# A change to a kernel

A Trainium2 kernel in raw Bass. Each change is traced through the code before it is run; then its result is given, and at the end why.

## The inputs

The reference program's inputs, by name, type and shape:

~~~text
x: float32 [8, 512, 512]
ctx_1024: float32 [8, 512, 512]
g_xattn: float32 [2]
g_ffn: float32 [2]
L0_xattn_W_Q: float32 [512, 512]
L0_xattn_b_Q: float32 [512]
L0_xattn_W_K: float32 [512, 512]
L0_xattn_b_K: float32 [512]
L0_xattn_W_V: float32 [512, 512]
L0_xattn_b_V: float32 [512]
L0_xattn_W_O: float32 [512, 512]
L0_xattn_b_O: float32 [512]
L0_ffn_w_gate: float32 [2048, 512]
L0_ffn_w_up: float32 [2048, 512]
L0_ffn_w_down: float32 [512, 2048]
L1_ffn_weight: float32 [512, 512]
L1_ffn_bias: float32 [512]
L1_ffn_delta_w: float32 [512, 16]
L1_ffn_delta_act: float32 [1]
~~~

## The kernel

This version passes the check below. Parts that the changes do not touch are left out, as marked.

~~~python
import concourse.bass as bass
import concourse.mybir as mybir
import math
from contextlib import ExitStack
F32, F32R, BF16 = mybir.dt.float32, mybir.dt.float32r, mybir.dt.bfloat16
ALU = mybir.AluOpType
ACT = mybir.ActivationFunctionType
AX = mybir.AxisListType
P = 128
EPS = 1e-5
ROUND = 12582912.0
class Clock:
    def __init__(self, period, batches):
        self.period, self.batches, self.steps = period, batches, []
    def add(self, time, rank, name, *args):
        self.steps.append((time, rank, name, args))
    def order(self, late={}):
        placed = []
        for n, (time, rank, name, args) in enumerate(self.steps):
            time += late.get(name, 0)
            placed.append((time % self.period, rank, n, -(time // self.period), name, args))
        return [(shift, name, args) for _, _, _, shift, name, args in sorted(placed)]
    def unrolled(self, engine, window, late={}):
        order = self.order(late)
        shifts = [shift for shift, _, _ in order]
        for it in range(-max(shifts), self.batches - min(shifts)):
            for shift, name, args in order:
                if 0 <= it + shift < self.batches:
                    window(it, shift, name, args)
    def run(self, engine, window, late={}):
        order = self.order(late)
        shifts = [shift for shift, _, _ in order]
        def emit(it):
            for shift, name, args in order:
                if not isinstance(it, int) or 0 <= it + shift < self.batches:
                    window(it, shift, name, args)
# ... lines 37 to 39 left out
        for it in range(-max(shifts), lo):
# ... lines 41 to 44 left out
        for it in range(hi, self.batches - min(shifts)):
            emit(it)
def run_chain(engine, one, two, three, joins, after_one=None, after_two=None):
    def emit(ck, order, window, it):
        for shift, name, args in order:
            if not isinstance(it, int) or 0 <= it + shift < ck.batches:
                window(it, shift, name, args)
    def timed(ck, late, order, its, origin, scale, window):
        when = {(name, args): time + late.get(name, 0) for time, _, name, args in ck.steps}
        return [(origin + scale * ((it + shift) * ck.period + when[name, args]), window, it, shift, name, args)
                for it in its for shift, name, args in order if 0 <= it + shift < ck.batches]
    def merge(*parts):
        for _, window, it, shift, name, args in sorted((entry for part in parts for entry in part), key=lambda entry: entry[0]):
            window(it, shift, name, args)
    def plan(ck, late):
        order = ck.order(late)
        shifts = [shift for shift, _, _ in order]
        lo = max(1, -min(shifts))
        return order, -max(shifts), lo, max(lo, ck.batches - max(shifts)), ck.batches - min(shifts)
# ... lines 64 to 82 left out
    for it in range(hi3, end3):
        emit(ck3, order3, window3, it)
PASSED = {}
def count_from(begun, engine, sem, it, shift, per_batch, count, unit=1):
# ... lines 87 to 98 left out
def wait_count(engine, sem, *args):
    count_from(0, engine, sem, *args)
def sync_wait(sp, held, *args):
    wait_count(sp, *args)
    sp.sem_inc(held, 1)
class Turns:
    def __init__(self, banks, users, batches, read_out):
        self.banks, self.users, self.batches, self.read_out = banks, users, batches, read_out
        self.turn = {key: n for n, (_, key) in enumerate(users)}
        assert len(users) % len(banks) == 0
    def bank(self, *key):
        return self.banks[self.turn[key] % len(self.banks)]
    def wait_free(self, engine, it, *key):
        n, back = self.turn[key] - len(self.banks), 0
        while back <= 3:
            while n < 0:
                n, back = n + len(self.users), back + 1
            shift, who = self.users[n]
            if not isinstance(it, int) or 0 <= it - back + shift < self.batches:
                self.read_out(engine, it, shift - back, who)
                return
            n -= len(self.banks)
def attention_steps(nc, ctx, NB, x, ctx_in, w_q, b_q, w_k, b_k, w_v, b_v, spill, attn_t, ctx_t, ffn_w, w_o, b_o, weight, delta_w,
                    delta_act, g_xattn, g_ffn, w1_code, code_t):
    S, D = x.shape[1], x.shape[2]
    DH = 32
    T, C, G, J = S // P, D // P, D // P, P // DH
    SCALE = float(DH) ** -0.5
    HI, LO = 0, 1
    Q, K = 0, 1
    STAGE = 4
    PASSES = [(HI, HI), (LO, HI), (HI, LO)]
    CH = 4
    UNITS = 3 * CH
    BL = 32
    NBL = D // BL
    N = ffn_w[0].shape[0]
    EXP_BITS = 0x7F800000
    FP4_MAX, TINY, BETA, RANGE, LN2, QMAX = 6.0, 1e-30, 4.0, 0.5, 0.6931471805599453, 127.0
    I32 = mybir.dt.int32
    SUM_FIRST, QSTEPS = 1, 6 + 6 * C
    CODE_IN = {n: k for k, n in enumerate((14, 15, 16, 17, 19, 20, 21, 23, 24, 25, 27, 28))}
    def k0(name, shape, dt=F32):
        return ctx.enter_context(nc.sbuf_tensor("k0_" + name, shape, dt))
    def k1(name, shape, dt=F32):
        return ctx.enter_context(nc.sbuf_tensor("k1_" + name, shape, dt))
    def here():
        return -(-nc.sbuf_base // 32) * 32
# ... lines 147 to 155 left out
    wo = k0("wo", [P, C, 2, D], F32R)
# ... lines 157 to 161 left out
    def blocks(ap):
        return ap.rearrange("p (b n) -> p b n", n=BL)
    def spread(ap, count):
        return ap.unsqueeze(2).broadcast_to([P, count, BL])
    def sb(name, shape, dt):
        place[name] = here()
        return ctx.enter_context(nc.sbuf_tensor("a_" + name, shape, dt))
    def pb(name):
        return ctx.enter_context(nc.psum_tensor("a_" + name, [P, 512], F32))
    def sem(name):
        return ctx.enter_context(nc.semaphore("a_" + name))
# ... lines 173 to 176 left out
    def staged(n, cols):
        return probs[:, n].rearrange("p a b -> p (a b)").rearrange("p (c e) -> p c e", c=C)[:, :, cols]
    SPLIT_AT = (1, 2, 2 + C, 2 + 2 * C, 3 + 2 * C)
    def pieces(n, h, cols):
        to, src = w["qkv"[n]][:, :, h, cols], staged(n, cols)
        if n == 2:
            return [(to, src)]
        to, src = to.rearrange("p c (g r j) -> p c g r j", r=DH, j=J), src.rearrange("p c (g j r) -> p c g r j", r=DH, j=J)
        if cols.stop == P:
            return [(to[:, :, 0], src[:, :, 0])]
        return [(to[:, c], src[:, c]) for c in range(C)]
    stage = sb("stage", [P, STAGE, D], F32)
    wsum = sb("wsum", [P, 2048], F32)
# ... lines 190 to 212 left out
    def unit(k):
        per = wsrc[k // CH].shape[1] // CH
        return per, wsrc[k // CH][:, k % CH * per:(k % CH + 1) * per, :]
# ... lines 216 to 218 left out
    pvb, den = pb("pvb"), pb("den")
# ... lines 220 to 227 left out
    v_full, v_done = sem("v_full"), sem("v_done")
    mt_full, mt_done = sem("mt_full"), sem("mt_done")
    mx_full, mx_done = sem("mx_full"), sem("mx_done")
    s_full, exp_done = sem("s_full"), sem("exp_done")
# ... lines 232 to 241 left out
    wo_loaded, wo_hi, wo_lo, bo_loaded, bo_done = (sem(n) for n in ("wo_loaded", "wo_hi", "wo_lo", "bo_loaded", "bo_done"))
    ct_stored = sem("ct_stored")
# ... lines 244 to 247 left out
    U, BURST, PERIOD = 8, 128, 160
    def slot(n):
        return PERIOD * (n // 16) + U * (n % 16)
    def ahead(n):
        return round(slot(int(n // 1)) + (n % 1) * U) - 3 * PERIOD
    at = dict(load=(-860, -850, -740, -730), ln1=(-827, -822, -667, -662), norm=(-796, -786, -636, -626), tload=6, spill=20, act_norm=3, act_turn=4, dve_turn=8,
              act_qk=6, dve_qk=11, act_v=8, dve_max=5, act_exp=5, mt=-46, mrow=8, act_mt=3, acc=12, pv=7, den=28,
              recip=34, recip_step=16, norm_out=98, bias=108, store=118, pool_ln=9)
# ... lines 256 to 258 left out
    DIRECT = (0, K)
    K_FIRST = 30
    STORE_CT = (50, 57.5)
    ck = Clock(G * PERIOD, NB)
    for i in range(T):
        ck.add(at["load"][i], 9, "load", i)
        ck.add(at["ln1"][i], 8, "ln1", i)
        ck.add(at["norm"][i], 8, "norm", i)
        ck.add(ahead(tx_at[i]), 1, "t", i)
        ck.add(ahead(tx_at[i]) + at["tload"], 9, "load", T + i)
        ck.add(ahead(tc_at[i]), 1, "t", T + i)
        for c in range(C):
            ck.add(round(7.4 * (i * C + c)), 2, "v", i, c)
    for n, slot_n in enumerate(STORE_CT):
        ck.add(ahead(slot_n), 9, "ctstore", n)
    for g in range(G):
        base = g * PERIOD
        for side in (Q, K):
            for c in range(C):
                ck.add(ahead(qk_at[g, side] + 1.15 * c), 3, "qk", g, side, c)
                if (g, side) == (1, K):
                    ck.add(ahead(K_FIRST) + c, 3, "qk_first", g, side, c)
            ck.add(ahead(qk_at[g, side] + 1.15 * (C - 1)) + at["spill"], 9, "spill", g, side)
            ck.add(ahead(fill_at[g, side]), 9, "fill", g, side)
        for i in range(T * J):
            ck.add(slot(16 * g - 19 + i), 4, "max", g, i)
            ck.add(base + i * U, 5, "score", g, i)
            if i >= J:
                ck.add(base + i * U + at["acc"], 7, "acc", g, i // J, i % J)
        ck.add(base + at["mt"], 0, "mt", g)
        ck.add(base + at["mt"] + at["mrow"], 9, "mrow", g)
        for k in range(T):
            ck.add(base + BURST + k * at["pv"], 6, "pv", g, k)
        ck.add(base + BURST + at["den"], 6, "den", g)
        for q in range(T):
            ck.add(base + BURST + at["recip"] + q * at["recip_step"], 7, "recip", g, q)
            if g == G - 1:
                ck.add(base + BURST + at["den"] + 4 + 2 * q, 7, "recip_last", g, q)
        for rank, name in ((8, "norm_out"), (8, "bias"), (9, "store")):
            ck.add(base + BURST + at[name], rank, name, g)
            if g == G - 1:
                ck.add(base + BURST + at["den"] + dict(norm_out=14, bias=20, store=26)[name], rank, name + "_last", g)
    for g in range(G):
        base = g * PERIOD
        ck.add(base + BURST + 26, 9, "uload", g + 1, "sum")
        ck.add(base + {1: 50, 2: -36}.get(g, 38), 9, "uload", g, "code")
        ck.add(base + BURST + 2, 9, "sum", g, 0)
        ck.add(base + BURST + 10, 9, "sum", g, 1)
        ck.add(base + BURST + 2, 9, "uround", g, 0)
        ck.add(base + BURST + 10, 9, "uround", g, 1)
        ck.add(base + BURST + 12, 9, "uclip", g, 0)
        ck.add(base + BURST + 20, 9, "uclip", g, 1)
        ck.add(base + BURST + 29, 9, "ucode", g)
        ck.add(base + BURST + 44, 9, "ustore", g)
    ck.add(PERIOD + BURST + at["den"], 9, "wscale")
    ck.add(PERIOD + 60, 9, "woload")
    ck.add(PERIOD + BURST + 2, 9, "wohigh")
    ck.add(PERIOD + BURST + 20, 9, "wolow")
    for k, tick in enumerate((74, 88, 112, BURST + 14)):
        ck.add((G - 1) * PERIOD + tick, 6, "pv_last", G - 1, k)
    for k, tick in enumerate((5, 35, 125, 150, 178, 206, 234, 290, 318, 346, 374, 402)):
        ck.add(tick, 9, "uturn", k // CH, k % CH)
    ck.add(60, 9, "boload")
    ck.add(110, 9, "boscale")
    def read_out(pe, it, shift, who):
        kind, n = who[0], who[1]
        if kind == "t":
            wait_count(pe, t_hi, it, shift, 2 * T, n + 1)
            wait_count(pe, t_lo, it, shift, 2 * T, n + 1)
        elif kind == "qk":
            wait_count(pe, qk_hi, it, shift, 2 * G, 2 * n + who[2] + 1)
            wait_count(pe, qk_lo, it, shift, 2 * G, 2 * n + who[2] + 1)
        else:
            wait_count(pe, v_done, it, shift, T, n + 1)
    users = []
    for shift, name, args in ck.order():
        if name == "t":
            users.append((shift, ("t", args[0])))
        elif name in ("qk", "v") and args[-1] == 0:
            users.append((shift, (name, *args[:-1])))
    turns = Turns(work, users, NB, read_out)
    def spills(g, side):
        return (G - 1, g) if side == K else (G, g + 1)
    def stage_wait(engine, it, shift, i):
        b = it + shift
        if b == 0 and i >= T:
            engine.wait_ge(ctx_first[i - T], 16)
        else:
            engine.wait_ge(loaded[i % STAGE], 16 * (2 * b + i // T + (b == 0)))
    def sync(sp):
        def load_biases():
            for n, src in enumerate((b_q, b_k, b_v)):
                sp.dma_start(brow[n * G:(n + 1) * G, :], src.rearrange("(g p) -> g p", p=P)).then_inc(bias_loaded, 16)
        def load_small():
            sp.dma_start(gates[:, 0], g_xattn.partition_broadcast(P)).then_inc(small_loaded, 16)
            sp.dma_start(gates[:, 1], g_ffn.partition_broadcast(P)).then_inc(small_loaded, 16)
            sp.dma_start(cact[:, 0:1], delta_act.partition_broadcast(P)).then_inc(small_loaded, 16)
            sp.dma_start(cw.rearrange("p (o n) -> p o n", o=C), delta_w.rearrange("(o p) n -> p o n", p=P)).then_inc(small_loaded, 16)
        def load_weight(n, src, cols=slice(0, D), signal=None):
            sp.dma_start(staged(n, cols), src.rearrange("(c p) e -> p c e", p=P)[:, :, cols]).then_inc(signal or w_loaded[n], 16)
        def window(it, shift, name, args):
# ... lines 360 to 368 left out
                sp.dma_start(to, src[bass.ds(b, 1), (i % T) * P:(i % T + 1) * P, :])                            .then_inc(ctx_first[i - T] if b == 0 and i >= T else loaded[i % STAGE], 16)
                if b == 0 and i == T - 1:
                    load_weight(0, w_q, slice(0, P), w_first[0])
                    load_biases()
                if b == 0 and i == 2 * T - 1:
                    load_weight(1, w_k, slice(0, P), w_first[1])
                    load_weight(0, w_q, slice(P, D))
                    load_weight(1, w_k, slice(P, D))
                    load_weight(2, w_v)
                    load_small()
                    sp.dma_start(wsum[:].rearrange("p (c e) -> p c e", c=C), weight.rearrange("(c p) e -> p c e", p=P))\
                        .then_inc(q_loaded, 16)
            elif name == "ctstore":
                n, = args
                sync_wait(sp, held, t_lo, it, shift, 2 * T, 2 * T)
                sync_wait(sp, held, t_hi, it, shift, 2 * T, 2 * T)
                half = slice(n * C // 2, (n + 1) * C // 2)
                sp.dma_start(ctx_t[bass.ds(b, 1)].rearrange("o p (c n) -> (o p) c n", c=C)[:, half],
                             ct[:, half].rearrange("p c h s -> p c (h s)").bitcast(F32)).then_inc(ct_stored, 16)
            elif name == "spill" and args != DIRECT:
                g, side = args
                sync_wait(sp, held, qk_lo, it, shift, 2 * G, 2 * g + side + 1)
                sync_wait(sp, held, stacked[g][side], it, shift, 1, 0, 48)
                sp.dma_start(spill[g, side].rearrange("h p s -> p h s"), part[:, side].bitcast(F32))\
                    .then_inc(spilled[side], 16)
            elif name == "fill":
                g, side = args
# ... lines 396 to 414 left out
            elif name == "uload":
                n = b * G + args[0]
                if n == SUM_FIRST and args[1] == "sum":
                    sp.wait_ge(q_step, QSTEPS)
                    sp.dma_start(w1_code, wsum[:].rearrange("p (c e) -> p c e", c=C)).then_inc(q_stored, 16)
                    sp.wait_ge(q_stored, 16)
                if SUM_FIRST <= n < SUM_FIRST + UNITS and args[1] == "sum":
# ... lines 422 to 424 left out
                    per, src = unit(k)
                    sp.dma_start(wsum[:].rearrange("p (o i) -> p o i", o=per), src).then_inc(s_loaded, 16)
                if n in CODE_IN and args[1] == "code":
                    k = CODE_IN[n]
# ... lines 429 to 432 left out
                    per, src = unit(k)
                    sp.dma_start(wsum[:].rearrange("p (o i) -> p o i", o=per), src).then_inc(u_loaded, 16)
            elif name == "ustore" and b * G + args[0] in CODE_IN:
                k = CODE_IN[b * G + args[0]]
                sp.wait_ge(u_code, k + 1)
                sp.dma_start(code_t[k].rearrange("p (a n) -> p a n", a=4), codes).then_inc(u_stored, 16)
            elif name == "uturn" and b == NB - 1:
# ... lines 440 to 443 left out
                if k == 2 * CH:
                    sp.wait_ge(v_full, T * NB)
                sp.dma_start_transpose(wcode[:, k], code_t[k]).then_inc(gu_turned if k < 2 * CH else down_turned, 16)
            elif name == "woload" and b == NB - 1:
                sp.wait_ge(u_stored, 16 * UNITS)
                sp.dma_start(wsum[:].rearrange("p (c e) -> p c e", c=C), w_o.rearrange("(c p) e -> p c e", p=P))\
                    .then_inc(wo_loaded, 16)
            elif name == "boload" and b == NB - 1:
                sp.wait_ge(spilled[Q], 16 * G * NB)
# ... lines 453 to 455 left out
    def finish(sp):
        for s in stored:
            sp.wait_ge(s, NB * G // 2 * 16)
        sp.wait_ge(ct_stored, NB * 32)
        sp.wait_ge(q_stored, 16)
        sp.wait_ge(gu_turned, 16 * 2 * CH)
        sp.wait_ge(down_turned, 16 * CH)
    def tensor(pe):
        pe.wait_ge(pool_consts, 2)
        pe.wait_ge(consts, 1)
        def turn_biases():
            pe.wait_ge(bias_loaded, 48)
            pe.wait_ge(bias_put, 1)
            nc.tensor.transpose(den[:, 3 * G:6 * G], bpart[:], ident[0:3 * G, 0:3 * G])
            nc.tensor.transpose(den[:, 0:3 * G], brow[:], ident[0:3 * G, 0:3 * G]).then_inc(bias_turned, 1)
        def add_up(k):
            for j in range(J):
                last = nc.tensor.matmul(den[DH * j:DH * (j + 1), :], ones[:], probs[:, k, j, :], start=k == 0, stop=k == T - 1)
            return last
        def window(it, shift, name, args):
# ... lines 476 to 508 left out
            elif name == "v":
# ... lines 510 to 520 left out
                if c == C - 1:
                    last.then_inc(v_full, 1)
            elif name == "max":
                g, i = args
# ... lines 525 to 537 left out
            elif name == "score":
                g, i = args
                k, j = i // J, i % J
                if i == 0:
                    if isinstance(it, int) and it + shift == 0 and g == 0:
                        pe.wait_ge(pool_consts, 3)
                    wait_count(pe, mrow_put[g % 2], it, shift, G // 2, g // 2 + 1, 16)
                wait_count(pe, exp_done, it, shift, G * T * J, g * T * J + i - 1)
                nc.tensor.matmul(sc[i % 2][:], stack[0:97, g, K, j, k * P:(k + 1) * P], stack[0:97, g, Q, j, :],
                                 start=True, stop=True).then_inc(s_full, 1)
            elif name in ("pv", "pv_last"):
                g, k = args
                final = it + shift == NB - 1 and g == G - 1
                if final != (name == "pv_last"):
                    return
                wait_count(pe, exp_done, it, shift, G * T * J, g * T * J + (k + 1) * J)
                if k == 0:
                    wait_count(pe, attn_done, it, shift, G, g)
                if g == 0:
                    wait_count(pe, v_done, it, shift, T, k + 1)
                if final and k < T - 1:
                    if k == 0:
                        wait_count(pe, recip_done, it, shift, G * T, g * T)
                        wait_count(pe, mt_done, it, shift, G, G)
                    add_up(k)
                for j in range(J):
                    h = g * J + j
                    last = nc.tensor.matmul(pvb[DH * j:DH * (j + 1), :], v[:, k, h * DH:(h + 1) * DH], probs[:, k, j, :],
                                            start=k == 0, stop=k == T - 1)
                last.then_inc(pv_full, 1)
            elif name == "den":
                g, = args
                if it + shift == NB - 1 and g == G - 1:
                    add_up(T - 1).then_inc(den_full, 1)
                    return
                wait_count(pe, acc_done, it, shift, G * (T - 1) * J, (g + 1) * (T - 1) * J)
                wait_count(pe, recip_done, it, shift, G * T, g * T)
                wait_count(pe, mt_done, it, shift, G, g + 2)
                if it + shift == 3 and g == 1:
                    pe.wait_ge(summed, 2 * UNITS)
                    for j in range(J):
                        last = nc.tensor.matmul(den[DH * j:DH * (j + 1), 256:256 + 2 * UNITS], ones[:], sums[:],
                                                start=True, stop=True)
                    last.then_inc(totalled, 1)
                    pe.wait_ge(w_step, 1)
                for j in range(J):
# ... lines 584 to 586 left out
    def scalar(act):
        def split_weight(n, first):
            cols = slice(0, P) if first else slice(P, D)
            if n == 2:
                cols = slice(0, D)
            act.wait_ge(w_first[n] if first else w_loaded[n], 16)
            for to, at_n in pieces(n, HI, cols):
                nc.scalar.activation(to, at_n, ACT.Copy).then_inc(w_hi, 1)
        def small_tables():
            act.wait_ge(small_loaded, 64)
            nc.scalar.activation(gates[:], gates[:], ACT.Tanh).then_inc(gated, 1)
            nc.scalar.activation(cact[:, 0:1], cact[:, 0:1], ACT.Tanh, scale=BETA).then_inc(tanh_done, 1)
            nc.scalar.activation(cw, cw, ACT.Tanh, scale=BETA).then_inc(tanh_done, 1)
            act.wait_ge(tanh_done, 2)
            nc.scalar.activation(cact[:, 1:2], cact[:, 0:1], ACT.Exp, scale=RANGE * LN2).then_inc(exp2_done, 1)
            nc.scalar.activation(cw, cw, ACT.Exp, scale=RANGE * LN2).then_inc(exp2_done, 1)
        def put_biases():
            act.wait_ge(bias_turned, 1)
            flat = bias[:].rearrange("p n g -> p (n g)")
            nc.scalar.activation(flat[:, 0:2 * G], den[:, 3 * G:5 * G], ACT.Copy).then_inc(bias_done, 1)
            nc.scalar.activation(flat[:, 2 * G:3 * G], den[:, 2 * G:3 * G], ACT.Copy).then_inc(bias_done, 1)
            act.wait_ge(bias_done, 2)
        def window(it, shift, name, args):
            if name == "t":
# ... lines 611 to 614 left out
                if i == T:
                    wait_count(act, qk_full, it, shift, 2 * G, 0)
                    wait_count(act, v_full, it, shift, T, 0)
                    wait_count(act, ct_stored, it, shift, 2, 0, 16)
                wait_count(act, t_full, it, shift, 2 * T, i + 1)
                nc.scalar.activation(dst[:, :, HI, (i % T) * P:(i % T + 1) * P],
                                     turns.bank("t", i)[:].rearrange("p (c s) -> p c s", c=C), ACT.Copy).then_inc(t_hi, 1)
                if it + shift == 0 and i == 1:
                    split_weight(0, True)
                if it + shift == 0 and i == T - 2:
                    act.wait_ge(bias_loaded, 48)
                    nc.scalar.activation(bpart[:].rearrange("n (r j) -> n r j", j=J), brow[:].rearrange("n (j r) -> n r j", j=J),
                                         ACT.Copy).then_inc(bias_put, 1)
                if it + shift == 0 and i == T - 1:
                    put_biases()
# ... lines 630 to 653 left out
            elif name == "v" and args[1] == C - 1:
                i, _ = args
                wait_count(act, v_full, it, shift, T, i + 1)
                wait_count(act, pv_full, it, shift, G * T, i + 1 - T)
                nc.scalar.activation(v[:, i, :], turns.bank("v", i)[:], ACT.Copy).then_inc(v_done, 1)
            elif name == "mt":
                g, = args
                wait_count(act, mt_full, it, shift, G, g + 1)
                wait_count(act, mrow_put[g % 2], it, shift, G // 2, g // 2, 16)
                nc.scalar.activation(mrow[:, g % 2, :], den[0:J * T, 0:P], ACT.Copy).then_inc(mt_done, 1)
            elif name == "score":
                g, i = args
# ... lines 666 to 671 left out
                wait_count(act, acc_done, it, shift, G * (T - 1) * J, ((g - 1) * (T - 1) + max(k, 1) - 1) * J + j + 1)
                nc.scalar.activation(probs[:, k, j, :], sc[i % 2][:], ACT.Exp, scale=SCALE).then_inc(exp_done, 1)
            elif name in ("bias", "bias_last"):
                if (it + shift == NB - 1 and args[0] == G - 1) != name.endswith("_last"):
# ... lines 676 to 685 left out
                    act.wait_ge(s_loaded, 16 * (k + 1))
                nc.scalar.activation(half, half, ACT.Abs, accum_out=sums[:, 2 * k + h:2 * k + h + 1]).then_inc(summed, 1)
            elif name == "uround" and (it + shift) * G + args[0] in CODE_IN:
                g, h = args
                k = CODE_IN[(it + shift) * G + g]
                half = wsum[:, h * 1024:(h + 1) * 1024]
                if h == 0:
                    act.wait_ge(u_loaded, 16 * (k + 1))
                    if k == 0:
                        act.wait_ge(w_scaled, 1)
                nc.scalar.activation(half, half, ACT.Copy, scale=scale_w[:, k // CH:k // CH + 1], bias=ROUND).then_inc(u_round, 1)
            elif name == "wohigh" and it + shift == NB - 1:
                act.wait_ge(wo_loaded, 16)
                act.wait_ge(v_full, T * NB)
                act.wait_ge(ct_stored, NB * 32)
                nc.scalar.activation(wo[:, :, HI, :], wsum[:].rearrange("p (c e) -> p c e", c=C), ACT.Copy).then_inc(wo_hi, 1)
        return ck, window, dict(score=at["act_exp"], t=at["act_turn"], qk=at["act_qk"], v=at["act_v"], norm=at["act_norm"], mt=at["act_mt"])
    def vector(dve):
        nc.vector.memset(ones[:], 1.0)
        nc.vector.memset(mhalf[:], -0.5)
        nc.vector.memset(minus[:], -1.0)
        nc.vector.memset(eps[:], EPS).then_inc(consts, 1)
        def quantise(n):
            c, step = (n - 6) // 6, n if n < 6 else 6 + (n - 6) % 6
            u, m = wsum[:], wmag
            if n >= 6:
                u, m = u[:, c * D:(c + 1) * D], m[:, c * D:(c + 1) * D]
            if n:
# ... lines 714 to 739 left out
        def split_weight(n, first):
            dve.wait_ge(w_hi, SPLIT_AT[n if first else n + 2])
            cols = slice(0, P) if first else slice(P, D)
            for (to, at_n), (high, _) in zip(pieces(n, LO, cols), pieces(n, HI, cols)):
                nc.vector.tensor_tensor(to, at_n, high.bitcast(F32), ALU.subtract).then_inc(w_lo, 1)
        def window(it, shift, name, args):
            if name == "ln1":
# ... lines 747 to 755 left out
            elif name == "t":
# ... lines 757 to 760 left out
                nc.vector.tensor_tensor(dst[:, :, LO, at], turns.bank("t", i)[:].rearrange("p (c s) -> p c s", c=C),
                                        dst[:, :, HI, at].bitcast(F32), ALU.subtract).then_inc(t_lo, 1)
                if it + shift == 0 and i == 1:
                    split_weight(0, True)
# ... lines 765 to 768 left out
            elif name == "qk" and args[2] == C - 1:
# ... lines 770 to 773 left out
                nc.vector.scalar_tensor_tensor(part[:, side, LO, :], turns.bank("qk", g, side)[:], bias[:, side, g:g + 1],
                                               part[:, side, HI, :].bitcast(F32), ALU.add, ALU.subtract).then_inc(qk_lo, 1)
                if it + shift == 0 and (g, side) == (0, K):
                    split_weight(1, False)
# ... lines 778 to 799 left out
            elif name in ("recip", "recip_last"):
# ... lines 801 to 804 left out
                wait_count(dve, den_full, it, shift, G, g + 1)
                nc.vector.reciprocal(attn[:, g % 2, q * P:(q + 1) * P], den[:, q * P:(q + 1) * P]).then_inc(recip_done, 1)
            elif name in ("norm_out", "norm_out_last"):
                if (it + shift == NB - 1 and args[0] == G - 1) != name.endswith("_last"):
# ... lines 809 to 828 left out
            elif name == "uclip" and (it + shift) * G + args[0] in CODE_IN:
                g, h = args
                k = CODE_IN[(it + shift) * G + g]
                half = slice(h * 1024, (h + 1) * 1024)
                dve.wait_ge(u_round, 2 * k + h + 1)
                if h:
                    dve.wait_ge(u_clip, 2 * k + 1)
                nc.vector.tensor_scalar(codes[:, 2 * h:2 * h + 2], wsum[:, half].rearrange("p (a n) -> p a n", a=2), ROUND, 1.0, ALU.subtract, ALU.min).then_inc(u_clip, 1)
            elif name == "ucode" and (it + shift) * G + args[0] in CODE_IN:
                k = CODE_IN[(it + shift) * G + args[0]]
                dve.wait_ge(u_clip, 2 * k + 2)
                nc.vector.tensor_scalar(codes, codes, -1.0, None, ALU.max).then_inc(u_code, 1)
            elif name == "wolow" and it + shift == NB - 1:
                dve.wait_ge(wo_hi, 1)
                nc.vector.tensor_tensor(wo[:, :, LO, :], wsum[:].rearrange("p (c e) -> p c e", c=C), wo[:, :, HI, :].bitcast(F32),
                                        ALU.subtract).then_inc(wo_lo, 1)
            elif name == "boscale" and it + shift == NB - 1:
                dve.wait_ge(bo_loaded, 16)
                dve.wait_ge(gated, 1)
                nc.vector.tensor_scalar(bo, bo, gates[:, 0, 0:1], None, ALU.mult).then_inc(bo_done, 1)
        return ck, window, dict(max=at["dve_max"], t=at["dve_turn"], qk=at["dve_qk"])
    def gpsimd(pool):
        nc.gpsimd.memset(ident[:], 0.0).then_inc(pool_consts, 1)
        pool.wait_ge(pool_consts, 1)
        nc.gpsimd.affine_select(out=ident[:], in_=ident[:], compare_op=ALU.not_equal, fill=1.0, base=0,
                                pattern=[[-1, P]], channel_multiplier=1).then_inc(pool_consts, 1)
        pool.wait_ge(pool_consts, 2)
        pool.wait_ge(consts, 1)
        def ones_row():
            pool.wait_ge(ln_bias, T)
            nc.gpsimd.memset(stack[96:97, :, K].bitcast(F32), 1.0).then_inc(pool_consts, 1)
            pool.wait_ge(pool_consts, 3)
            pool.wait_ge(w_hi, SPLIT_AT[4])
            pool.wait_ge(w_lo, SPLIT_AT[3])
            nc.gpsimd.tensor_tensor(w["v"][:, :, LO, :], probs[:, 2], w["v"][:, :, HI, :].bitcast(F32),
                                    ALU.subtract).then_inc(wv_lo, 1)
        def window(it, shift, name, args):
            if name == "ln1":
# ... lines 867 to 880 left out
            elif name == "acc" and not (it + shift == NB - 1 and args[0] == G - 1):
                g, k, j = args
                wait_count(pool, exp_done, it, shift, G * T * J, g * T * J + k * J + j + 1)
                if k == 1:
                    wait_count(pool, den_full, it, shift, G, g)
# ... lines 886 to 889 left out
        return ck, window, dict(ln1=at["pool_ln"])
    def xt_free(engine):
        engine.wait_ge(qk_full, 2 * G * NB)
    def stage_free(engine):
        engine.wait_ge(t_full, 2 * T * NB)
    def stack_free(engine, g):
        engine.wait_ge(s_full, (G * (NB - 1) + g + 1) * T * J)
    def put(engine, b):
        for s in stored:
            engine.wait_ge(s, 16 * (b + 1) * G // 2)
    def bo_ready(engine):
        engine.wait_ge(bo_done, 1)
    def wo_ready(engine):
        engine.wait_ge(wo_hi, 1)
        engine.wait_ge(wo_lo, 1)
    def work_free(engine):
        engine.wait_ge(v_done, T * NB)
        for s in (qk_hi, qk_lo):
            engine.wait_ge(s, 2 * G * NB)
        for s in (t_hi, t_lo):
            engine.wait_ge(s, 2 * T * NB)
    def mx_free(engine):
        engine.wait_ge(mx_done, G * T * J * NB)
    def sc_free(engine):
        engine.wait_ge(exp_done, G * T * J * NB)
    def den_free(engine):
        engine.wait_ge(recip_done, G * T * NB)
    def pvb_free(engine):
        engine.wait_ge(attn_done, G * NB)
    def gu_codes(engine):
        engine.wait_ge(gu_turned, 16 * 2 * CH)
    def down_codes(engine):
        engine.wait_ge(down_turned, 16 * CH)
# ... lines 923 to 943 left out
def ffn_steps(nc, ctx, NB, banks, weights, att, x, attn_t, x_out, ln_out):
    S, D = x.shape[1], x.shape[2]
    wo, wcode, bo, coef, gates, eps, mhalf, minus = (weights[n] for n in ("wo", "wcode", "bo", "coef", "gates",
                                                                           "eps", "mhalf", "minus"))
    N = 4 * S
    gu_code = wcode.rearrange("p k (o c) n -> p k o c n", c=D // P)
    T, C, M = S // P, D // P, N // 512
    R = N // P
    assert wcode.shape[1] == 3 * M
    HI, LO = 0, 1
    PASSES = [(HI, HI), (LO, HI), (HI, LO)]
    X4 = 4
    QMAX = 127.0
    place = {}
    spot, room = att["place"], [weights["small_at"]]
    def over(name, shape, dt, offset):
        place[name] = offset
        return nc.alloc_sbuf_tensor_at("b_" + name, shape, dt, offset=offset)
    def small(name, shape):
        room.append(room[-1] + -(-4 * math.prod(shape[1:]) // 32) * 32)
        return nc.alloc_sbuf_tensor_at("b_" + name, shape, F32, offset=room[-2])
    def sem(name):
        return ctx.enter_context(nc.semaphore("b_" + name))
# ... lines 967 to 1009 left out
    W = 100
    at = dict(load=-300, split=-255, o=-148, ln1=-107, norm=-72, quant=-65, xcode=-45, xturn=-40, gu=0, gu_step=13,
              hmax=64, hquant=82, hcode=107, hturn=118, down=173, store=210, ln2=210, nstore=228, x1=35, sig=14, hid=19,
              act_norm=0, act_quant=13, act_hquant=8, x2=31, pool_split=10, pool_ln=7)
    ck = Clock(W * T, NB)
    for t in range(T):
        base = W * t
# ... lines 1017 to 1061 left out
    def finish(sp):
        sp.wait_ge(n_stored, NB * 16)
        for s in stored:
            sp.wait_ge(s, NB * T // 2 * 16)
# ... lines 1066 to 1104 left out
    def scalar(act):
        def window(it, shift, name, args):
            t = args[0]
            if name == "split":
                wait_count(act, a_loaded[t % 2], it, shift, T // 2, t // 2 + 1, 16)
                wait_count(act, o_full, it, shift, T, t - 1)
                if isinstance(it, int) and it + shift == 0 and t < 2:
                    att["stage_free"](act)
                nc.scalar.activation(apart[:, t % 2, HI], araw[:, t % 2], ACT.Copy).then_inc(a_hi, 1)
            elif name == "norm":
                wait_count(act, ln_bias, it, shift, T, t + 1)
# ... lines 1116 to 1125 left out
            elif name == "xcode":
                wait_count(act, xq_ready, it, shift, T, t + 1)
                wait_count(act, xq_put[t % 2], it, shift, T // 2, t // 2, 16)
                if isinstance(it, int) and it + shift == 0 and t < 2:
                    att["stack_free"](act, 0)
                nc.scalar.activation(xcode[:, t % 2, :], xn[:, t % 2, :], ACT.Copy, bias=-ROUND).then_inc(xcode_done, 1)
            elif name == "gu":
                m = args[1]
# ... lines 1134 to 1143 left out
        return ck, window, dict(gu=at["sig"], norm=at["act_norm"], quant=at["act_quant"], hquant=at["act_hquant"])
    def vector(dve):
        def window(it, shift, name, args):
# ... lines 1147 to 1166 left out
                def step(n):
                    wait_count(dve, tok_step, it, shift, T * 5, t * 5 + n)
# ... lines 1169 to 1199 left out
                def step(n):
                    wait_count(dve, h_step, it, shift, T * 5, t * 5 + n)
# ... lines 1202 to 1208 left out
            elif name == "hcode":
                wait_count(dve, hq_ready, it, shift, T, t + 1)
                wait_count(dve, hq_put[t % 2], it, shift, T // 2, t // 2, 16)
                if isinstance(it, int) and it + shift == 0 and t < 2:
                    att["stack_free"](dve, 2)
                nc.vector.tensor_scalar(hcode[:, t % 2, :], hid[:, t % 2, :], ROUND, None, ALU.subtract).then_inc(hcode_done, 1)
            elif name == "down":
                wait_count(dve, d_full, it, shift, T, t + 1)
# ... lines 1217 to 1232 left out
        return ck, window, dict(o=at["x1"], hid=at["hid"], down=at["x2"])
    def gpsimd(pool):
        def window(it, shift, name, args):
            t = args[0]
            if name == "split":
# ... lines 1238 to 1243 left out
                nc.gpsimd.tensor_tensor(apart[:, t % 2, LO], araw[:, t % 2], apart[:, t % 2, HI].bitcast(F32),
                                        ALU.subtract).then_inc(a_lo, 1)
            elif name == "ln1":
                wait_count(pool, ln_mv, it, shift, T, t + 1)
# ... lines 1248 to 1270 left out
        return ck, window, dict(split=at["pool_split"], ln1=at["pool_ln"], ln2=at["pool_ln"])
    last = NB * T
    def o_read(engine):
        engine.wait_ge(x1_done, last)
    def o_ended(engine):
        engine.wait_ge(o_full, last)
    def gu_read(engine):
        engine.wait_ge(sig_done, last * M)
        engine.wait_ge(hid_done, last * M)
    def gu_ended(engine):
        engine.wait_ge(gu_full, last * M)
    def a_read(engine):
        engine.wait_ge(a_hi, last)
        engine.wait_ge(a_lo, last)
    def d_read(engine):
        engine.wait_ge(x2_done, last)
    def put(engine, b, t):
        engine.wait_ge(stored[t % 2], 16 * ((b * T + t) // 2 + 1))
    def norm_put(engine, b):
        engine.wait_ge(n_stored, 16 * (b + 1))
# ... lines 1291 to 1293 left out
def final_steps(nc, ctx, NB, banks, weights, att, ffn, x, ctx_in, ctx_t, ln_in, w1_code, bias_in, x_out):
    S, D = x.shape[1], x.shape[2]
    cact, gates, ident, eps, mhalf, minus = (weights[n] for n in ("cact", "gates", "ident", "eps", "mhalf", "minus"))
    T, C = S // P, D // P
    PAIR = 2
    TT = PAIR * T
    BL = 32
    NBL = D // BL
    HI, LO = 0, 1
    PASSES = [(HI, HI), (LO, HI), (HI, LO)]
    EXP_BITS = 0x7F800000
    MAGIC = 2.0 ** 22
    FP4_MAX, TINY = 6.0, 1e-30
    I32 = mybir.dt.int32
    def sem(name):
        return ctx.enter_context(nc.semaphore("c_" + name))
    held, counted = att["held"], {}
    def onward(name):
        handle, counted[id(handle)] = att["ends"][name]
        return handle
    def wait_count(engine, sem, *args):
        count_from(counted.get(id(sem), 0), engine, sem, *args)
    def sync_wait(sp, held, *args):
        wait_count(sp, *args)
        sp.sem_inc(held, 1)
    w1_loaded, w1_turned, w1_hi, w1_lo, bf_loaded, bf_done = (sem(n) for n in ("w1_loaded", "w1_turned", "w1_hi", "w1_lo",
                                                                               "bf_loaded", "bf_done"))
    def blocks(ap):
        return ap.rearrange("p (b n) -> p b n", n=BL)
    def spread(ap):
        return ap.unsqueeze(2).broadcast_to([P, NBL, BL])
    XR, CR, R2 = 8, 4, 2
    place, room, spot, wcode_at = ffn["place"], ffn["room"], att["place"], weights["wcode_at"]
    def over(name, shape, dt, offset):
        return nc.alloc_sbuf_tensor_at("c_" + name, shape, dt, offset=offset)
    def small(name, shape):
        room.append(room[-1] + -(-4 * math.prod(shape[1:]) // 32) * 32)
        assert room[-1] <= weights["small_at"] + 2048
        return nc.alloc_sbuf_tensor_at("c_" + name, shape, F32, offset=room[-2])
# ... lines 1333 to 1366 left out
    exp_done, p_hi, mag_done, yt_done = (onward(n) for n in ("exp_done", "mt_done", "biased", "summed"))
# ... lines 1368 to 1373 left out
    W = 100
    at = dict(cload=-400, cload_step=99, csplit=-300, csplit_step=100, ctload=-420, xload=-190, norm=-70, xturn=-31,
              score=0, recip=58, pturn=74, pv=132, ln2=175, norm2=206, scale=(216, 236, 238, 240), mag=288, quant=(300, 305, 310),
              yturn=336, ycopy=470, ffn=479, store=502, max=34, exp=44, x3=35, out=23, act_turn=6, act_split=20, pool_split=30,
              dve_turn=13, pool_scale=4, pool_quant=8, pool_ln=0)
    ck = Clock(W * TT, NB // PAIR)
    for t in range(TT):
        base = W * t
# ... lines 1382 to 1398 left out
    def read_out(pe, it, shift, who):
        kind, t = who
        for s in {"xturn": (x_hi, x_lo), "pturn": (p_hi, p_lo)}[kind]:
            wait_count(pe, s, it, shift, TT, t + 1)
# ... lines 1403 to 1446 left out
    def finish(sp):
        for s in stored:
            sp.wait_ge(s, NB * T // R2 * 16)
    def tensor(pe):
        def turn(name, it, t, src, signal):
            turns.wait_free(pe, it, name, t)
            if isinstance(it, int) and it <= 0 and t < T:
                (ffn["o_read"] if (name, t) == ("xturn", 0) else ffn["gu_read"])(pe)
            for c in range(C):
                last = nc.tensor.transpose(turns.bank(name, t)[:, c * P:(c + 1) * P], src[:, c * P:(c + 1) * P], ident[:])
            last.then_inc(signal, 1)
        def turn_w1(o):
            pe.wait_ge(w1_loaded, 16)
            if o:
                pe.wait_ge(w1_lo, o)
            if o == 2:
                ffn["d_read"](pe)
            for c in range(C):
                last = nc.tensor.transpose(bank_w1[o][:, c * P:(c + 1) * P], w1raw[:, o, c * P:(c + 1) * P], ident[:])
            last.then_inc(w1_turned, 1)
        def window(it, shift, name, args):
# ... lines 1468 to 1472 left out
            elif name == "pturn":
                wait_count(pe, exp_done, it, shift, TT, t + 1)
                turn(name, it, t, probs[:, t % R2, :], p_turned)
            elif name == "score":
# ... lines 1477 to 1481 left out
                if k == 0:
                    wait_count(pe, ct_loaded[h], it, shift, 1, 1, 16)
                wait_count(pe, exp_done, it, shift, TT, t - 1)
                for c in range(C):
                    for n, (a, m) in enumerate(PASSES):
# ... lines 1487 to 1517 left out
    def scalar(act):
        def split(name, it, t):
            return turns.bank(name, t)[:].rearrange("p (c s) -> p c s", c=C)
        def window(it, shift, name, args):
            t = args[0]
            h, k = t // T, t % T
            if name == "csplit":
                wait_count(act, c_loaded[t % CR], it, shift, TT // CR, t // CR + 1, 16)
                if k == 0:
                    wait_count(act, pv_full, it, shift, TT, t + T - TT)
                    if isinstance(it, int) and it + shift == 0 and h:
                        ffn["gu_ended"](act)
                nc.scalar.activation(cn[h][:, k, HI, :], craw[:, t % CR, :], ACT.Copy).then_inc(cn_hi, 1)
            elif name == "norm" and args[1] == 0:
                if k == 0:
# ... lines 1533 to 1545 left out
            elif name == "xturn":
                wait_count(act, x_turned, it, shift, TT, t + 1)
                wait_count(act, s_full, it, shift, TT, t - 1)
                nc.scalar.activation(xt[:, t % R2, :, HI, :], split(name, it, t), ACT.Copy).then_inc(x_hi, 1)
            elif name == "mag":
                wait_count(act, scaled_y, it, shift, TT, t + 1)
# ... lines 1552 to 1575 left out
        return ck, window, dict(score=at["exp"], xturn=at["act_turn"], pturn=at["act_turn"], csplit=at["act_split"])
    def vector(dve):
        def low(name, it, t, dst, hi, signal):
            nc.vector.tensor_tensor(dst, turns.bank(name, t)[:].rearrange("p (c s) -> p c s", c=C), hi.bitcast(F32),
                                    ALU.subtract).then_inc(signal, 1)
# ... lines 1581 to 1658 left out
        return ck, window, dict(score=at["max"], pv=at["x3"], ffn=at["out"], xturn=at["dve_turn"], pturn=at["dve_turn"])
# ... lines 1660 to 1702 left out
        return ck, window, dict(scale=at["pool_scale"], quant=at["pool_quant"], ln=at["pool_ln"], csplit=at["pool_split"])
    return dict(sync=sync, tensor=tensor, scalar=scalar, vector=vector, gpsimd=gpsimd), finish, ck
def program(nc, NB, x, ctx_in, w_q, b_q, w_k, b_k, w_v, b_v, spill, attn_t, ctx_t, ffn_w, w_o, b_o, w1, delta_w, delta_act,
            g_xattn, g_ffn, w1_code, code_t, x_mid, ln_mid, bias1, out):
    JOINS = ((5085, 1.15), (3165, 0.64))
# ... lines 1708 to 1715 left out
            def _(sp):
                run_chain(sp, one["sync"](sp), two["sync"](sp), three["sync"](sp), JOINS, att["finish"], ffn["finish"])
                finish(sp)
            @block.tensor
            def _(pe):
                run_chain(pe, one["tensor"](pe), two["tensor"](pe), three["tensor"](pe), JOINS)
            @block.scalar
            def _(act):
                run_chain(act, one["scalar"](act), two["scalar"](act), three["scalar"](act), JOINS)
            @block.vector
            def _(dve):
                run_chain(dve, one["vector"](dve), two["vector"](dve), three["vector"](dve), JOINS)
            @block.gpsimd
            def _(pool):
                run_chain(pool, one["gpsimd"](pool), two["gpsimd"](pool), three["gpsimd"](pool), JOINS)
def build_program(nc, x, ctx_in, g_xattn, g_ffn, w_q, b_q, w_k, b_k, w_v, b_v, w_o, b_o, w_gate, w_up, w_down,
                  w1, bias1, delta_w, delta_act, out):
    NB, S, D = x.shape
    spill = nc.dram_tensor("spill", [4, 2, 2, P, S], F32, kind="Internal").ap()
    attn_t = nc.dram_tensor("attn_t", [NB, D // P, P, S], F32, kind="Internal").ap()
    ctx_t = nc.dram_tensor("ctx_t", [NB, P, D // P * 2 * S], F32, kind="Internal").ap()
    ln_mid = nc.dram_tensor("ln_mid", [NB, P, S // P * 2], F32, kind="Internal").ap()
    x_mid = nc.dram_tensor("x_mid", [NB, S, D], F32, kind="Internal").ap()
    code_t = nc.dram_tensor("code_t", [12, P, 2048], BF16, kind="Internal").ap()
    w1_code = nc.dram_tensor("w1_code", [P, D // P, D], F32, kind="Internal").ap()
    program(nc, NB, x, ctx_in, w_q, b_q, w_k, b_k, w_v, b_v, spill, attn_t, ctx_t, (w_gate, w_up, w_down), w_o, b_o, w1, delta_w, delta_act,
            g_xattn, g_ffn, w1_code, code_t, x_mid, ln_mid, bias1, out)
_INS = ["x", "ctx_1024", "g_xattn", "g_ffn", "L0_xattn_W_Q", "L0_xattn_b_Q", "L0_xattn_W_K", "L0_xattn_b_K",
        "L0_xattn_W_V", "L0_xattn_b_V", "L0_xattn_W_O", "L0_xattn_b_O", "L0_ffn_w_gate", "L0_ffn_w_up",
        "L0_ffn_w_down", "L1_ffn_weight", "L1_ffn_bias", "L1_ffn_delta_w", "L1_ffn_delta_act"]
_OUTS = [((8, 512, 512), "float32")]
def kernel(**inputs):
# ... lines 1748 to 1752 left out
    arrays, args = {}, []
    for name in _INS:
        a = _np.ascontiguousarray(inputs[name])
        arrays[f"in_{name}_dram"] = a
        args.append(nc.dram_tensor(f"in_{name}_dram", a.shape, _mybir.dt.from_np(a.dtype), kind="ExternalInput").ap())
    for i, (shape, dtype) in enumerate(_OUTS):
        dt = _mybir.dt.from_np(_np.dtype(dtype))
        args.append(nc.dram_tensor(f"out_{i}_dram", shape, dt, kind="ExternalOutput").ap())
# ... lines 1761 to 1765 left out
~~~

## The check

Each version is built for the chip and then run in the instruction-level simulator with its race detector on. The run must end, and the outputs must be finite and agree with the reference within bounds. A version can fail by a data race, a semaphore race, a deadlock, NaN or inf, wrong values, a read of memory that it has not written, or a refusal by the build. The simulator fills memory that was never written with NaN and refuses most reads of bytes that still belong to an earlier tile.

## Change 1, to the kernel above

~~~diff
--- before.py
+++ after.py
@@ -271,6 +271,7 @@
             ck.add(round(7.4 * (i * C + c)), 2, "v", i, c)
     for n, slot_n in enumerate(STORE_CT):
         ck.add(ahead(slot_n), 9, "ctstore", n)
+    ck.add(126, 9, "ctstore_last", 1)
     for g in range(G):
         base = g * PERIOD
         for side in (Q, K):
@@ -290,10 +291,12 @@
         for k in range(T):
             ck.add(base + BURST + k * at["pv"], 6, "pv", g, k)
         ck.add(base + BURST + at["den"], 6, "den", g)
+        if g == G - 1:
+            ck.add(base + BURST - 2, 6, "den_last", g)
         for q in range(T):
             ck.add(base + BURST + at["recip"] + q * at["recip_step"], 7, "recip", g, q)
             if g == G - 1:
-                ck.add(base + BURST + at["den"] + 4 + 2 * q, 7, "recip_last", g, q)
+                ck.add(base + BURST + 4, 7, "recip_last", g, q)
         for rank, name in ((8, "norm_out"), (8, "bias"), (9, "store")):
             ck.add(base + BURST + at[name], rank, name, g)
             if g == G - 1:
@@ -312,11 +315,12 @@
         ck.add(base + BURST + 44, 9, "ustore", g)
     ck.add(PERIOD + BURST + at["den"], 9, "wscale")
     ck.add(PERIOD + 60, 9, "woload")
-    ck.add(PERIOD + BURST + 2, 9, "wohigh")
-    ck.add(PERIOD + BURST + 20, 9, "wolow")
+    for c in range(C):
+        ck.add(PERIOD + BURST + 2 + 10 * c, 9, "wohigh", c)
+        ck.add(PERIOD + BURST + 16 + 14 * c, 9, "wolow", c)
     for k, tick in enumerate((74, 88, 112, BURST + 14)):
         ck.add((G - 1) * PERIOD + tick, 6, "pv_last", G - 1, k)
-    for k, tick in enumerate((5, 35, 125, 150, 178, 206, 234, 290, 318, 346, 374, 402)):
+    for k, tick in enumerate((5, 130, 158, 186, 214, 290, 312, 334, 356, 378, 400, 446)):
         ck.add(tick, 9, "uturn", k // CH, k % CH)
     ck.add(60, 9, "boload")
     ck.add(110, 9, "boscale")
@@ -378,8 +382,10 @@
                     load_small()
                     sp.dma_start(wsum[:].rearrange("p (c e) -> p c e", c=C), weight.rearrange("(c p) e -> p c e", p=P))\
                         .then_inc(q_loaded, 16)
-            elif name == "ctstore":
+            elif name in ("ctstore", "ctstore_last"):
                 n, = args
+                if (b == NB - 1 and n == 1) != (name == "ctstore_last"):
+                    return
                 sync_wait(sp, held, t_lo, it, shift, 2 * T, 2 * T)
                 sync_wait(sp, held, t_hi, it, shift, 2 * T, 2 * T)
                 half = slice(n * C // 2, (n + 1) * C // 2)
@@ -565,9 +571,12 @@
                     last = nc.tensor.matmul(pvb[DH * j:DH * (j + 1), :], v[:, k, h * DH:(h + 1) * DH], probs[:, k, j, :],
                                             start=k == 0, stop=k == T - 1)
                 last.then_inc(pv_full, 1)
-            elif name == "den":
+            elif name in ("den", "den_last"):
                 g, = args
+                if (it + shift == NB - 1 and g == G - 1) != (name == "den_last"):
+                    return
                 if it + shift == NB - 1 and g == G - 1:
+                    wait_count(pe, exp_done, it, shift, G * T * J, (g + 1) * T * J)
                     add_up(T - 1).then_inc(den_full, 1)
                     return
                 wait_count(pe, acc_done, it, shift, G * (T - 1) * J, (g + 1) * (T - 1) * J)
@@ -695,10 +704,12 @@
                         act.wait_ge(w_scaled, 1)
                 nc.scalar.activation(half, half, ACT.Copy, scale=scale_w[:, k // CH:k // CH + 1], bias=ROUND).then_inc(u_round, 1)
             elif name == "wohigh" and it + shift == NB - 1:
-                act.wait_ge(wo_loaded, 16)
-                act.wait_ge(v_full, T * NB)
-                act.wait_ge(ct_stored, NB * 32)
-                nc.scalar.activation(wo[:, :, HI, :], wsum[:].rearrange("p (c e) -> p c e", c=C), ACT.Copy).then_inc(wo_hi, 1)
+                c, = args
+                if c == 0:
+                    act.wait_ge(wo_loaded, 16)
+                    act.wait_ge(v_full, T * NB)
+                    act.wait_ge(ct_stored, NB * 32)
+                nc.scalar.activation(wo[:, c, HI, :], wsum[:, c * D:(c + 1) * D], ACT.Copy).then_inc(wo_hi, 1)
         return ck, window, dict(score=at["act_exp"], t=at["act_turn"], qk=at["act_qk"], v=at["act_v"], norm=at["act_norm"], mt=at["act_mt"])
     def vector(dve):
         nc.vector.memset(ones[:], 1.0)
@@ -839,9 +850,10 @@
                 dve.wait_ge(u_clip, 2 * k + 2)
                 nc.vector.tensor_scalar(codes, codes, -1.0, None, ALU.max).then_inc(u_code, 1)
             elif name == "wolow" and it + shift == NB - 1:
-                dve.wait_ge(wo_hi, 1)
-                nc.vector.tensor_tensor(wo[:, :, LO, :], wsum[:].rearrange("p (c e) -> p c e", c=C), wo[:, :, HI, :].bitcast(F32),
-                                        ALU.subtract).then_inc(wo_lo, 1)
+                c, = args
+                dve.wait_ge(wo_hi, c + 1)
+                nc.vector.tensor_tensor(wo[:, c, LO, :], wsum[:, c * D:(c + 1) * D], wo[:, c, HI, :].bitcast(F32), ALU.subtract)\
+                    .then_inc(wo_lo, 1)
             elif name == "boscale" and it + shift == NB - 1:
                 dve.wait_ge(bo_loaded, 16)
                 dve.wait_ge(gated, 1)
@@ -900,8 +912,8 @@
     def bo_ready(engine):
         engine.wait_ge(bo_done, 1)
     def wo_ready(engine):
-        engine.wait_ge(wo_hi, 1)
-        engine.wait_ge(wo_lo, 1)
+        engine.wait_ge(wo_hi, C)
+        engine.wait_ge(wo_lo, C)
     def work_free(engine):
         engine.wait_ge(v_done, T * NB)
         for s in (qk_hi, qk_lo):
~~~

### Trace

1. Hunks in diff order.
 - The clock gains `ctstore_last` at tick 126 (buffer `ct`, DRAM `ctx_t`).
 - `den_last` is added at `base + BURST - 2`, and all four `recip_last` move to `base + BURST + 4` (bank `den`, `den_full`, `recip_done`).
 - `wohigh` and `wolow` become C steps each (`wo`, `wsum`, `wo_hi`, `wo_lo`).
 - The `uturn` ticks change (`wcode`, `gu_turned`, `down_turned`).
 - `sync` filters `ctstore` against `ctstore_last`.
 - `tensor` filters `den` against `den_last` and adds an `exp_done` wait.
 - `scalar` and `vector` split the `wo` work by c.
 - `wo_ready` waits for C instead of 1.

2. Numbers. The output is (8, 512, 512), so NB=8 and S=D=512, and T=C=G=J=4. The clock period is 640. With JOINS 5085 and scale 1.15, the second part starts in the last batch: its loads sit at 5085-345=4740, tick 260 of batch 7, and its `gu` at tick 605.

3. Do the one-time filters fire inside a register loop? Loads at -860 give shift 2, the maximum. In `plan`, `hi` is `max(lo, ck.batches - max(shifts))` = 6. The new steps have times 126, 606 and 290 to 346, all shift 0, so they reach batch 7 only at it=7, which is an unrolled iteration. The comparison has the form that `final` and the `uturn` branch already use, and for shift 0 every iteration before it=7 is an earlier batch. False is the right answer for all of them.

4. Is a context store lost or doubled? For b=0 to 6, n=0 and n=1 go out from `ctstore`, and `ctstore_last` returns, since (False) != (True). For b=7, n=0 goes from `ctstore`; n=1 returns there and is issued by `ctstore_last` at tick 126. That makes 16 DMAs, so `ct_stored` ends at 256 = NB*32, which `finish` and `wohigh` expect. The return precedes both `sync_wait` calls, so `held` grows by the same amount.

5. Can the later store read an overwritten `ct`? The old tick was ahead(57.5) = 480+72+4-480 = 76; it is now 126. No ninth batch exists to refill `ct`. The `wohigh` waits (`v_full` 32, `ct_stored` 256) indicate that `wo` follows `ct` in those bytes. They run at c == 0, ahead of every `wo` write on the in-order ScalarE queue. The store at 126 also precedes `woload` at 220 on the issuing queue, so ScalarE at 290 does not wait for something stuck behind itself.

6. `wohigh` and `wolow`, c=0..3. ScalarE writes `wo[:, c, HI, :]` from `wsum[:, c*512:(c+1)*512]` at 290, 300, 310, 320, and VectorE follows at 304, 318, 332, 346. VectorE waits for `wo_hi` >= c+1: 1, 2, 3, 4. Each increment rides on its ACTIVATE and comes from one engine, so value c+1 covers chunk c. `wo_loaded`, `v_full` and `ct_stored` reach VectorE through the same chain. Each chunk is 512 columns of the [P, C, 2, D] tensor, all in SBUF and starting at partition 0; the four cover 2048 columns exactly, the size of `wsum`.

7. Does a consumer accept a partial `wo`? `wo_ready` now waits for `wo_hi` 4 and `wo_lo` 4, the totals. The second part's `o` step stands at 5085-170=4915, tick 435, after 346. The `ends` table is in omitted lines; the printed `onward` names (`exp_done`, `mt_done`, `biased`, `summed`) include neither of these semaphores.

8. `uturn` moves: 5, then 130, 158, 186, 214, 290 and on to 446. Every step except k=0 is later than before. Could lateness break ordering? The last `ustore` is at unit 28: batch 7, g=0, tick 172. The k=8 step, now at 356, keeps `sp.wait_ge(v_full, T * NB)`. Readers wait for `gu_turned` 128 and `down_turned` 64, the full sums, so partial DMA counts decide nothing. The transposes remain on one issuing stream. The first waits of `uturn` are left out, and their text is unchanged.

9. The final denominator. In batch 7 with g=3, `pv_last` k=0,1,2 stand at 554, 568, 592 and call `add_up(0..2)`; `den_last` at 606 calls `add_up(3)`; `pv_last` k=3 is at 622. So the chain on `den` is start at k=0, then 1, 2, stop at 3. Does `add_up(3)` read probabilities that are ready? Formerly the exp wait of `pv_last` k=3 stood before it on TensorE. That cover is gone, and the new wait asks for (3+1)*16 = 64 of 64, all of batch 7. It closes the read.

10. Is `den_full` still incremented once per group? For g=3 of batch 7, `den` returns at 636 and `den_last` acts at 606. For earlier batches `den_last` returns and `den` does its usual work. Groups 0 to 2 of batch 7 have only `den`. The total stays 32.

11. Bank conflicts on `den`: after `add_up(3)` the remaining `pv_last` k=3 writes `pvb`, another tensor. The four reciprocals at 612 wait for `den_full` g+1 before reading. They write four disjoint 128-column ranges, so equal ticks do no harm, and the sorts keep q order. The previous group's reads are covered by `recip_done` and `mt_done` at `pv_last` k=0.

12. Deadlock question: VectorE may block at 612 for `den_last` at 606, which needs the last exp on ScalarE at 600+5=605. That exp needs scores up to 600 and `acc_done` of the previous group. The producers named here are scheduled earlier than their consumers, and the printed lines show no cycle back to VectorE work after 612. The merge body is partly left out.

13. One order did reverse: `den_full` used to follow the last `pv` and now precedes it. Does `norm_out_last` at 650 wait on `pv_full` itself, or only on `recip_done`? Its waits are in omitted lines. In the printed lines, `pv_full` is incremented by every k and `pvb_free` uses `attn_done`. Nothing printed shows a reader of `pvb` relying on `den_full`, so no fault can be rested on it. It stays the main open risk, and if present it would be a data race on `pvb`.

14. Weighing: step 4's counts balance, steps 6 and 7 keep per-chunk ordering, and step 9's removed cover is replaced by the added `exp_done` wait. The riskiest new access is `add_up(T - 1)` ahead of `pv_last` k=3, closed by `wait_count(pe, exp_done, it, shift, G * T * J, (g + 1) * T * J)`. The forecast is a pass, with the unseen `norm_out` wait as the remaining doubt.

Verdict before the run: it passes the check (chance of passing: 82 in 100).

### Result

The version passed the check. It also gave the right result on a Trainium2 chip.

## Why change 1 passed

A near version failed with a data race:

~~~text
RaceCondition: Single-core race (core 0)
READ(a_probs) without proper synchronization with prior op WRITE(a_probs) which is Activation instruction #843, but this READ is only synchronized with Activation instructions through #842.
Prior Instruction I-11659 : ACT Activation wait:S[a_acc_done]>=371 out=[dt.float32@a_probs_set+7168:[[8192, 128], [1, 512]]] in=[dt.float32@a_sc0_set:[[512, 128], [1, 512]], 0, 0.1767766952966369, 0] func=ActivationFunctionType.Exp  update:S[a_exp_done]++1
[cut]
~~~

From that version to this one:

~~~diff
--- before.py
+++ after.py
@@ -577,4 +577,5 @@
                     return
                 if it + shift == NB - 1 and g == G - 1:
+                    wait_count(pe, exp_done, it, shift, G * T * J, (g + 1) * T * J)
                     add_up(T - 1).then_inc(den_full, 1)
                     return
~~~

The weakest place is the early final denominator. In batch 7, `den_last` stands at tick 606, before `pv_last` k=3 at 622; the old `den` stood at 636. That `pv_last` asks for `exp_done` 64 of the batch. The move takes this wait from in front of `add_up(T - 1)`, which reads `probs[:, 3, j, :]` for j=0..3.

What remains in front is the wait of score i=15, `g * T * J + i - 1` = 62. It covers exps 0 to 13 of group 3, not 14 and 15.

The near version's message fits exactly. Offset 7168 is 14 × 512, so k=3, j=2, which is exp 14. Its `a_acc_done` wait of 371 is 7 × 48 + 35, and (2 × 3 + 2) × 4 + 3 = 35 for g=3, k=3, j=2. "Only synchronized" through #842 is exp 13.

The added `wait_count(pe, exp_done, it, shift, G * T * J, (g + 1) * T * J)` asks for 64, the last exp included.

The rule comes from the code and the message: a TensorE read needs a wait covering each ScalarE write it reads. The older kernel was protected by the `pv_last` wait standing first. This version also ran correctly on the chip.

The trace in hindsight. The forecast was right. Step 9 decided it: it names the cover lost when `den_last` precedes `pv_last` k=3, and closes it with the wait for 64, the very line the near version lacks. It did not work out that the score waits reach only 62.

Step 13 rested on left-out `norm_out` waits; the pass shows no `pvb` race in this program under the detector, without showing which line closes it. Steps 7, 8 and 12 also leaned partly on left-out lines (`ends`, the first `uturn` waits, the merge body); no deadlock or race appeared there.

To carry over. When a read is moved ahead of another instruction on its engine, list the waits that instruction supplied, and compute how far the remaining earlier waits reach against the last write the moved read needs.
